# A change to a kernel

A Trainium2 kernel in raw Bass. Each change is traced through the code before it is run; then its result is given, and at the end why.

## The inputs

From the reference program:

~~~python
kernel_name = 'mk_seq_postln_d1_jaxref_r4_2717a1'
~~~

The reference program's inputs, by name, type and shape:

~~~text
L0_attn_x: float32 [16, 1024, 256]
L0_attn_Wq: float32 [256, 256]
L0_attn_bq: float32 [256]
L0_attn_Wk: float32 [256, 256]
L0_attn_bk: float32 [256]
L0_attn_Wv: float32 [256, 256]
L0_attn_bv: float32 [256]
L0_attn_Wo: float32 [256, 256]
L0_attn_bo: float32 [256]
L0_ffn_W1: float32 [1024, 256]
L0_ffn_b1: float32 [1024]
L0_ffn_W2: float32 [256, 1024]
L0_ffn_b2: float32 [256]
~~~

## The kernel

This version passes the check below. Parts that the changes do not touch are left out, as marked.

~~~python
import numpy as np
import concourse.bass as bass
from concourse import mybir
from contextlib import ExitStack
B, S, D = 16, 1024, 256
H, HD = 16, 16
F = 1024
P = 128
G = 4
HG = H // G
TQ = S // G
TL = TQ // P
TT = S // P
KC = D // P
FT = F // P
QH = 2
NQ = S // QH
STEPS = QH * TT
VW = HD + 1
PARTS = 2
TERMS = 3
ROWS = TERMS * HD
# ... lines 23 to 28 stand in the diff
EPS = 1e-5
Q_SCALE = HD ** -0.5
# ... lines 31 to 37 stand in the diff
RECIP_AT = (13, 1)
FIRST_NORM = {(2, 1): "stats 0", (2, 3): "stats 1", (3, 1): "moments 0"}
SECOND_NORM = {(0, 0): "sum 0", (0, 1): "sum 1", (0, 2): "stats 0", (0, 3): "stats 1", (1, 1): "moments 0"}
# ... lines 41 to 49 left out
    for at, table in zip(projected(b, g), PROJ_JOBS):
        if step in table:
            return "proj", at, table[step]
    if tail and step in TAIL_JOBS:
# ... lines 54 to 60 left out
    before = 4 * (STEPS - MAX_AHEAD)
# ... lines 62 to 66 left out
    at = (n + 4 * MAX_AHEAD) % (4 * STEPS)
    return b + (g + ahead) // G, (g + ahead) % G, [(at, at)]
def in_first_unit():
    before = 4 * (STEPS - MAX_AHEAD)
    parts, at = [], 0
    for n in range(before):
        p = n // 4 * 2 + n % 2
        tiles = []
# ... lines 75 to 77 left out
        parts.append(tiles)
    return parts
FIRST_TILES = in_first_unit()
def tile_of(n):
# ... lines 82 to 88 stand in the diff
        for step in END_STEPS.split(", "):
            kind, name = step.strip().split(" ", 1)
            at = quarter if kind == "new" else quarter - 1
            if 0 <= at < G:
                yield kind, at, name
def wait_used(engine, semaphore, count):
    if count > 0:
        engine.wait_ge(semaphore, count)
def build(nc, x, xt, wqk, bqk, wv, bvc, wo, bo, w1, b1, w2, b2, rope, ident, out):
# ... lines 98 to 102 left out
    AX = mybir.AxisListType
# ... lines 104 to 108 left out
    with ExitStack() as ctx:
        def sb(name, shape, dt=fp32):
            return ctx.enter_context(nc.sbuf_tensor(name, shape, dt))
        def pb(name, shape):
            return ctx.enter_context(nc.psum_tensor(name, shape, fp32))
        def sem(name):
            return ctx.enter_context(nc.semaphore(name))
        id_sb = sb("id_sb", [P, P])
        ones = sb("ones", [P, P])
        wqk_r = [sb(f"wqk_r{i}", [P, KC, 2, 2, P], fp32r) for i in range(2)]
        bqk_sb = sb("bqk_sb", [P, 2, 2])
        wv_r = [sb(f"wv_r{i}", [P, KC, D], fp32r) for i in range(2)]
        wo_sb = sb("wo_sb", [P, KC, D])
        w1_sb = sb("w1_sb", [P, KC, F], fp32r)
        w2_sb = sb("w2_sb", [P, FT, D], fp32r)
        b1_sb = sb("b1_sb", [P, FT])
        bvc_sb = sb("bvc_sb", [P, KC])
        bo_sb = sb("bo_sb", [P, D])
# ... lines 127 to 129 left out
        asum = sb("asum", [P, 2])
        thr = sb("thr", [P, 2, 2])
        xt_sb = sb("xt_sb", [P, KC, TQ])
        xt_r = [sb(f"xt_r{i}", [P, KC, TQ], fp32r) for i in range(2)]
        ev_sb = sb("ev_sb", [P, 2, TQ])
        od_sb = sb("od_sb", [P, 2, TQ])
# ... lines 136 to 139 left out
        v_st = sb("v_st", [P, G, TL, HG, VW])
        qa = [sb(f"qa{i}", [P, HALF, S], fp32r) for i in range(RING)]
        ka = [sb(f"ka{i}", [P, HALF, S], fp32r) for i in range(RING)]
        v_sb = [sb(f"v_sb{i}", [P, TT, HG, VW]) for i in range(2)]
# ... lines 144 to 150 stand in the diff
        den = sb("den", [P, H * TQ // P])
        rden = sb("rden", [P, H * TQ // P])
        att_t = sb("att_t", [P, KC, TQ])
        xn = sb("xn", [P, TL, D])
# ... lines 155 to 160 left out
        h1 = sb("h1", [P, TL, D])
        h1b = sb("h1b", [P, TL, D])
        h1_t = [sb(f"h1_t{i}", [P, KC * TQ], fp32r) for i in range(2)]
        hid = [sb(f"hid{i}", [P, 2, TQ]) for i in range(2)]
        hid_r = [sb(f"hid_r{i}", [P, FT, TQ], fp32r) for i in range(2)]
        y2 = sb("y2", [P, TL, D])
        st2 = sb("st2", [P, TL, 6])
        mv2 = sb("mv2", [P, TL, 2])
        ve2 = sb("ve2", [P, TL])
# ... lines 170 to 181 stand in the diff
            o_loaded den_loaded recip_done rd_stored rd_loaded att_done t3_ready t3_taken y_done stats_done moments_done
            var_done rstd_done h1_centred h1_done t4_ready t4_taken f_ready f_taken hid_high hid_low t4_high t6_ready t6_taken
            xn_loaded xb_done h1b_done y2_done stats2_done moments2_done var2_done rstd2_done centred res_done out_stored""".split()
        s = {n: sem(n) for n in names}
        qk_loaded = [sem(f"qk_loaded{i}") for i in range(RING)]
        v_loaded = [sem(f"v_loaded{i}") for i in range(2)]
        at_stored = [sem(f"at_stored{i}") for i in range(QH)]
        def upto(b, g, each, n):
            return b * (G * each) + (g * each + n)
        block = ctx.enter_context(nc.Block())
        QK_DMAS = 2 * 2 * TERMS
        def slot_of(b, g):
            return (b * G + g) % RING
        def loads_of(b, g):
            return ((b * G + g) // RING + 1) * 16 * QK_DMAS
# ... lines 197 to 209 stand in the diff
            cos, sin = table_of(g)
            wait_used(wait, s["roped"], upto(b, g, 2, 0))
            wait_used(wait, s["parts_done"], upto(b, g, 1, 0))
            wait.wait_ge(s["even_taken"], upto(b, g, 1, 1))
            engine.tensor_tensor(rot[:, :, 0, :], ev_sb[:, :, :], cos, ALU.mult).then_inc(s["products"], 1)
            engine.tensor_tensor(rot[:, :, 1, :], ev_sb[:, :, :], sin, ALU.mult).then_inc(s["products"], 1)
        def rotate_odd(wait, engine, b, g):
            tt = engine.tensor_tensor
            cos, sin = table_of(g)
            wait.wait_ge(s["odd_taken"], upto(b, g, 1, 1))
            tt(os_[:, :, :], od_sb[:, :, :], sin, ALU.mult).then_inc(s["products"], 1)
            tt(oc[:, :, :], od_sb[:, :, :], cos, ALU.mult).then_inc(s["products"], 1)
            wait.wait_ge(s["products"], upto(b, g, 4, 4))
# ... lines 223 to 225 left out
            tt(rot[:, :, 0, :], rot[:, :, 0, :], os_[:, :, :], ALU.subtract).then_inc(s["roped"], 1)
            tt(rot[:, :, 1, :], rot[:, :, 1, :], oc[:, :, :], ALU.add).then_inc(s["roped"], 1)
        def split(wait, engine, b, g):
            tt = engine.tensor_tensor
            wait.wait_ge(s["roped"], upto(b, g, 2, 2))
            tt(parts[:, :, :, 1, :], rot[:, :, :, :], parts[:, :, :, 0, :], ALU.subtract).then_inc(s["parts_done"], 1)
        @block.sync
        def _(sp):
            def proj_in(b, g):
                wait_used(sp, s["xt_low"], upto(b, g, 1, 0))
                sp.dma_start(xt_sb[:, :, :], xt[b].rearrange("(c p) t -> p c t", p=P)[:, :, g * TQ:(g + 1) * TQ]
                             ).then_inc(s["xt_loaded"], 16)
            def proj_out(b, g):
                sp.wait_ge(s["v_taken"], upto(b, g, 1, 1))
# ... lines 240 to 242 left out
                for i in range(2):
                    sp.dma_start(
                        qk_d[b, i].rearrange("(p e) a t -> p (e a) t", e=2)[:, :, g * TQ:(g + 1) * TQ],
                        parts[:, i].rearrange("p e a t -> p (e a) t").bitcast(fp32)).then_inc(s["parts_stored"], 16)
            def load_qk(b, g):
# ... lines 248 to 254 stand in the diff
                        for n, a in enumerate(order):
                            base = half * UPPER + n * HD
                            sp.dma_start(ring[slot_of(b, g)][base:base + HD, :, :].bitcast(fp32), rows[half, a]
                                         ).then_inc(qk_loaded[slot_of(b, g)], 16)
            def load_v(b, g):
# ... lines 260 to 266 stand in the diff
                    base = half * UPPER + ROWS
                    sp.dma_start(qa[slot_of(b, g)][base:base + MROWS, :, :].rearrange("p h t -> p (h t)").bitcast(fp32),
                                 m_d[b, g][:, half * HALF * S:(half + 1) * HALF * S]).then_inc(s["m_loaded"], 16)
            def store_attention(b, g, qh):
                sp.wait_ge(s["o_taken"], upto(b, g, QH, qh + 1))
                sp.dma_start(at_d[b, g, :, qh * NQ:(qh + 1) * NQ], at_st[qh][:, :]).then_inc(at_stored[qh], 16)
# ... lines 273 to 276 left out
            def attention_in(b, g):
                heads = at_d[b].rearrange("g (j c) s -> (g j) c s", c=P // HG)[:, :, g * TQ:(g + 1) * TQ]
                sp.wait_ge(at_stored[g // QH], upto(b, G, 16, 0))
                sp.dma_start(den[:, :], heads[:, HD, :].rearrange("h (t c) -> h t c", c=H * TQ // P)).then_inc(s["den_loaded"], 16)
                wait_used(sp, s["att_done"], upto(b, g, 1, 0))
                for c in range(KC):
                    sp.dma_start(ao[:, c, :], heads[c * H // KC:(c + 1) * H // KC, 0:HD, :]).then_inc(s["o_loaded"], 16)
                sp.wait_ge(s["recip_done"], upto(b, g, 1, 1))
                sp.dma_start(rd_d[b, g].rearrange("h (t c) -> (h t) c", c=H * TQ // P), rden[:, :]).then_inc(s["rd_stored"], 16)
# ... lines 286 to 293 left out
            def unit(b, g, tail, last, first, tail_before):
                proj = projected(b, g)
# ... lines 296 to 339 left out
            sp.wait_ge(s["rows_set"], 2 * RING)
# ... lines 341 to 356 left out
                if g > 0:
                    tail_out(B - 1, g - 1)
            tail_out(B - 1, G - 1)
# ... lines 360 to 430 stand in the diff
                    if at == 0:
                        pe.wait_ge(qk_loaded[slot_of(b, g)], loads_of(b, g))
                    pe.wait_ge(s["s1_taken"], upto(b, g, NS1, at - 1))
# ... lines 434 to 465 stand in the diff
                    last = nc.tensor.matmul(ob[32 * j:32 * j + VW, :], v_sb[g % 2][:, tt, j, :], prob[st_ % 2][:, j, :],
                                            start=(tt == 0), stop=(tt == TT - 1))
                last.then_inc(s["pv_done"], 1)
            def weigh_before(b, g, st_, first):
                if st_ > 0:
# ... lines 471 to 519 stand in the diff
            batch(1)
            for b in range(2, B - 2):
                batch(b)
# ... lines 523 to 542 stand in the diff
                wait_used(act, at_stored[qh], upto(b, g, 16, 0))
                nc.scalar.activation(at_st[qh][:, :], ob[:, :], ACT.Copy).then_inc(s["o_taken"], 1)
            def split_x(b, g):
                act.wait_ge(s["xt_loaded"], upto(b, g, 16, 16))
                wait_used(act, s["v_ready"], upto(b, g, 1, 0))
                nc.scalar.activation(xt_r[0][:, :, :], xt_sb[:, :, :], ACT.Copy).then_inc(s["xt_high"], 1)
            def proj_job(b, g, name):
                if name == "v":
                    act.wait_ge(s["v_ready"], upto(b, g, 1, 1))
                    wait_used(act, s["v_stored"], upto(b, g, 16, 0))
# ... lines 553 to 559 stand in the diff
                full = ("even", "odd")[eo]
# ... lines 561 to 581 stand in the diff
                for g in range(G):
                    for st_ in range(STEPS):
                        exps(b, g, st_, 0)
                        if st_ == TT + 1:
# ... lines 586 to 596 stand in the diff
                        if st_ == SPLIT_STEP:
                            for at in projected_next(b, g):
                                split_x(*at)
            act.wait_ge(s["weights_loaded"], 48)
            for w, raw in ((wqk_r, wqk_raw), (wv_r, wv_raw)):
                high = w[0][:, :, :, :, :].rearrange("p c i e m -> p (c i e m)") if w is wqk_r else (
                    w[0][:, :, :].rearrange("p c f -> p (c f)"))
                nc.scalar.activation(high, raw, ACT.Copy).then_inc(s["weights_high"], 1)
            nc.scalar.activation(bqk_sb[:, 0, :], bqk_sb[:, 0, :], ACT.Copy, scale=Q_SCALE).then_inc(s["bias_scaled"], 1)
            split_x(0, 0)
            act.wait_ge(s["ones_set"], 1)
            act.wait_ge(s["bias_scaled"], 1)
            for g in range(G):
# ... lines 610 to 612 left out
                if g < 2:
                    act.wait_ge(s[("w1_loaded", "w2_loaded")[g]], 16)
                    nc.scalar.activation(hid_r[g][:, :, :].rearrange("p f t -> p (f t)"),
                                         prob[g][:, :, :].rearrange("p h q -> p (h q)"),
                                         ACT.Abs, accum_out=asum[:, g:g + 1]).then_inc(s["abs_summed"], 1)
# ... lines 618 to 629 left out
        def _(dve):
            def maximum(b, g, tiles):
                for at, n in tiles:
                    j, qt, kh = tile_of(n)
                    if at == 0:
                        wait_used(dve, s["max_done"], upto(b, g, 1, 0))
                    dve.wait_ge(s["s1_ready"], upto(b, g, NS1, at + 1))
                    nc.vector.reduce_max(mxp[:, kh, j * TT + qt:j * TT + qt + 1], ms[at % 2][:, :], AX.X
                                         ).then_inc(s["s1_taken"], 1)
# ... lines 639 to 654 stand in the diff
                    dve.wait_ge(s["stats" + tag], upto(b, g, TL, tl))
                nc.vector.bn_stats(stats[:, tl, :], src[:, tl, :]).then_inc(s["stats" + tag], 1)
            def moments_of(b, g, stats, moments, var, tag):
                nc.vector.bn_aggr(moments[:, 0, :], stats[:, 0, :]).then_inc(s["moments" + tag], 1)
                dve.wait_ge(s["moments" + tag], upto(b, g, TL, 1))
                dve.wait_ge(s["stats" + tag], upto(b, g, TL, 2))
                nc.vector.tensor_scalar(var[:, 0:1], moments[:, 0, 1:2], EPS, None, ALU.add).then_inc(s["var" + tag], 1)
                nc.vector.bn_aggr(moments[:, 1, :], stats[:, 1, :]).then_inc(s["moments" + tag], 1)
# ... lines 663 to 679 stand in the diff
                    return
                kind, tl = step.split()[0], int(step.split()[-1])
                if kind == "sum":
                    wait_used(dve, s["h1_done"], upto(b, g, 1, 0))
# ... lines 684 to 688 left out
            def second_norm(b, g, step, end=False):
                if step is None:
                    return
# ... lines 692 to 698 stand in the diff
                    moments_of(b, g, st2, mv2, ve2, "2_done")
            def batch(b, tail=True, last=False, tail_before=True):
                for g in range(G):
                    nxt = not (last and g == G - 1)
                    before = b - 1 + (g - 1) // G, (g - 1) % G
                    for st_ in range(STEPS):
                        for part in range(4):
# ... lines 706 to 710 left out
                            if tail:
                                first_norm(b - 1, g, FIRST_NORM.get((st_, part)))
                            if nxt and (st_, part) == LOW_MAXIMA_AT:
                                take_low_maxima(b + (g + 1) // G, (g + 1) % G)
# ... lines 715 to 721 stand in the diff
                                elif name == "t4":
                                    take_low_parts(*at)
                                elif name == "t3":
                                    first_norm(*at, "sum 0")
                                    first_norm(*at, "sum 1")
            nc.vector.memset(ob[:, :], 0.0).then_inc(s["ob_zero"], 1)
            nc.vector.memset(v_st[:, :, :, :, :].rearrange("p g t h c -> p (g t h c)"), 1.0)
            nc.vector.memset(ones[:, :], 1.0).then_inc(s["ones_set"], 1)
            for n, (w, raw) in enumerate(((wqk_r, wqk_raw), (wv_r, wv_raw))):
# ... lines 731 to 733 left out
                nc.vector.tensor_tensor(low, raw, high, ALU.subtract).then_inc(s["weights_low"], 1)
            dve.wait_ge(s["ones_set"], 1)
            dve.wait_ge(s["rope_loaded"], 16)
            for g in range(G):
                rotate_even(dve, nc.vector, 0, g)
# ... lines 739 to 745 stand in the diff
            dve.wait_ge(s["thr_half"], 2)
            nc.vector.tensor_scalar(thr[:, 1, :], thr[:, 0, :], -1.0, None, ALU.mult).then_inc(s["thresholds_set"], 1)
            dve.wait_ge(s["thresholds_set"], 1)
            for i, w in enumerate((w1_sb, w2_sb)):
                raw = prob[i][:, :, :].rearrange("p h q -> p (h q)")
                below = hid_r[0][:, :, :].rearrange("p f t -> p (f t)")
                if i:
                    dve.wait_ge(s["ternary_done"], i)
                nc.vector.tensor_scalar(below, raw, thr[:, 1, i:i + 1], None, ALU.is_lt).then_inc(s["signs_done"], 1)
# ... lines 755 to 771 stand in the diff
            batch(1, tail_before=False)
            for b in range(2, B - 2):
# ... lines 774 to 789 left out
        def _(pool):
            def add_bias(b, g, src_done, n, src, bias, dst, used, done):
                pool.wait_ge(s[src_done], n)
                wait_used(pool, s[used], upto(b, g, TL, 0))
                for tl in range(TL):
                    last = nc.gpsimd.tensor_tensor(dst[:, tl, :], src[:, tl, :], bias[:, :], ALU.add)
# ... lines 796 to 818 left out
                nc.gpsimd.tensor_tensor(att_t[:, :, :], ao[:, :, :], ar[:, :, :], ALU.mult).then_inc(s["att_done"], 1)
# ... lines 820 to 837 left out
            def unit(b, g, tail, tail_before):
                proj = projected(b, g)
# ... lines 840 to 901 left out
    one = np.float32(1.0)
# ... lines 903 to 908 left out
def kernel(**inputs):
# ... lines 910 to 935 left out
    args = [nc.dram_tensor(n, v.shape, mybir.dt.from_np(v.dtype), kind="ExternalInput").ap() for n, v in arrays.items()]
    args.append(nc.dram_tensor("out", (B, S, D), mybir.dt.float32, kind="ExternalOutput").ap())
# ... lines 938 to 940 left out
~~~

## The check

Each version is built for the chip and then run in the instruction-level simulator with its race detector on. The run must end, and the outputs must be finite and agree with the reference within bounds. A version can fail by a data race, a semaphore race, a deadlock, NaN or inf, wrong values, a read of memory that it has not written, or a refusal by the build. The simulator fills memory that was never written with NaN and refuses most reads of bytes that still belong to an earlier tile. The race detector takes semaphore waits and drains, with what follows from them, as order. Queue order serves between TensorE's matmuls and transposes, except in the row-tile case below; on another engine it does not order a compute instruction's write after an earlier compute instruction's read, whatever the distance. It also counts as data races, when nothing orders them, two engines on one PSUM bank and 32-partition quadrant, reads included; two matmuls from different row tiles of one tiling mode into one bank and quadrant; and two Pool instructions in which different Q7 cores both read or both write the same 16 partitions, the cores being counted from each operand's start partition. A wait on an engine's compute instruction covers its earlier compute instructions. Most reads of SBUF or PSUM bytes last written under another tensor's name are refused, padding included.

## Change 1, to the kernel above

~~~diff
--- before.py
+++ after.py
@@ -23,6 +23,7 @@
 MROWS = 2
 UPPER = P // 2
 RING = 3
+SC_BANKS = 3
 HALF = HG // 2
 Q_PARTS = [0, 0, 1]
 K_PARTS = [0, 1, 0]
@@ -31,7 +32,7 @@
 NS1 = HG * TT * 2
 MAX_AHEAD = 8
 PROJ_JOBS = [{2: "e", 3: "o", 4: "v"}, {10: "e", 11: "o", 12: "v"}]
-TAIL_JOBS = {1: "t3", 6: "t4", 7: "f0", 9: "f1", 10: "f2", 11: "f3", 13: "g0", 15: "g1"}
+TAIL_JOBS = {1: "t3", 6: "t4", 7: "f0", 9: "f1", 10: "f2", 11: "f3", 12: "g0", 13: "g1", 14: "g2", 15: "g3"}
 MX_STEP = 8
 SPLIT_STEP = 13
 SECOND_SPLIT_STEP = 6
@@ -82,7 +83,7 @@
     k, upper = n // 4, n % 4 < 2
     return HALF * upper + k // TT, k % TT, n % 2
 END_STEPS = """new recip 0, new t3, old f0, new sum 0, old f1, new sum 1, new stats 0, old f2, new stats 1, new moments 0, old f3,
-               old g0, old g1, new t4, after sum 0, after sum 1, after stats 0, after stats 1,
+               old g0, old g1, old g2, old g3, new t4, after sum 0, after sum 1, after stats 0, after stats 1,
                after moments 0""".replace("\n", " ")
 def end_steps():
     for quarter in range(G + 1):
@@ -144,7 +145,7 @@
         prob = [sb(f"prob{i}", [P, HG, NQ]) for i in range(2)]
         at_st = [sb(f"at_st{i}", [P, NQ]) for i in range(QH)]
         mxp = sb("mxp", [P, 2, HG * TT])
-        mx = sb("mx", [P, HG * TT])
+        mx = sb("mx", [P, P])
         nm = sb("nm", [HG * TT, MROWS, P], fp32r)
         ao = sb("ao", [P, KC, TQ])
         ar = sb("ar", [P, KC, TQ])
@@ -170,12 +171,12 @@
         rstd2 = sb("rstd2", [P, TL])
         wqk_raw = rot[:, :, :, :].rearrange("p i a t -> p (i a t)")
         wv_raw = os_[:, :, :].rearrange("p i t -> p (i t)")
-        sc = [pb(f"sc{i}", [P, 2, NQ]) for i in range(2)]
+        sc = [pb(f"sc{i}", [P, NQ]) for i in range(SC_BANKS)]
         ms = [pb(f"ms{i}", [P, 512]) for i in range(2)]
         ob = pb("ob", [P, NQ])
-        job = pb("job", [P, 512])
+        job = [pb(f"job{i}", [P, 512]) for i in range(2)]
         names = """weights_loaded weights_high weights_low xt_high xt_low rope_loaded bias_scaled bias_spread bias_ready bias_folded consts_loaded w1_loaded w2_loaded abs_summed sums_ready thresholds_set thr_half signs_done ternary_done
-            ones_set rows_set powers_set xt_loaded even_ready even_taken odd_ready odd_taken v_ready v_taken roped products
+            ones_set mx_set halves_done rows_set powers_set xt_loaded even_ready even_taken odd_ready odd_taken v_ready v_taken roped products
             rotated parts_done parts_stored v_stored
             m_stored m_loaded s1_ready s1_taken max_done mx_ready high_done mx_taken
             s2_ready exp_done pv_done o_taken ob_zero
@@ -197,13 +198,14 @@
         def operand(ring, b, g, j, rows):
             base = j // HALF * UPPER
             return ring[slot_of(b, g)][base:base + rows, j % HALF, :]
-        def bank_of(name, end):
+        def banks_of(name, end):
             if end and name[0] == "f":
-                pair = int(name[1]) % 2
-                return f"sc{pair}", sc[pair][:, 0, :]
+                return ((sc[0], sc[1]), (sc[2], ms[1]))[int(name[1]) % 2]
             if end and name[0] == "g":
-                return "ms0", ms[0][:, :]
-            return "job", job[:, :]
+                return ms[0], ob
+            return job
+        def half_of(tokens, half):
+            return tokens[:, :].rearrange("p (k h i) -> p k h i", h=2, i=UPPER)[:, :, half, :]
         def table_of(g):
             return (cs_sb[:, i, g * TQ:(g + 1) * TQ].unsqueeze(1).broadcast_to([P, 2, TQ]) for i in range(2))
         def rotate_even(wait, engine, b, g):
@@ -248,7 +250,7 @@
                 if g == 0:
                     sp.wait_ge(s["v_stored"], upto(b, G, 16, 0))
                     sp.wait_ge(s["parts_stored"], upto(b, G, 32, 0))
-                wait_used(sp, s["s2_ready"], upto(b, g, 2 * STEPS, (1 - RING) * 2 * STEPS))
+                wait_used(sp, s["s2_ready"], upto(b, g, HG * STEPS, (1 - RING) * HG * STEPS))
                 for i, ring, order in ((1, ka, K_PARTS), (0, qa, Q_PARTS)):
                     rows = qk_d[b, i, g * HG * HD:(g + 1) * HG * HD].rearrange("(u h r) a t -> u a r h t", u=2, r=HD)
                     for half in range(2):
@@ -260,7 +262,7 @@
                 sp.dma_start(v_sb[g % 2][:, :, :, :].rearrange("p t h c -> p (t h c)"), v_d[b, g]
                              ).then_inc(v_loaded[g % 2], 16)
             def move_maxima(b, g):
-                sp.wait_ge(s["mx_taken"], upto(b, g, 1, 1))
+                sp.wait_ge(s["mx_taken"], upto(b, g, 2, 2))
                 sp.dma_start(m_d[b, g].rearrange("m (r c) -> r m c", c=P), nm[:, :, :].bitcast(fp32)).then_inc(s["m_stored"], 16)
                 sp.wait_ge(s["m_stored"], upto(b, g, 16, 16))
                 for half in range(2):
@@ -360,71 +362,87 @@
             sp.wait_ge(s["out_stored"], 16 * B * G)
         @block.tensor
         def _(pe):
-            def proj_job(b, g, kind, bank_free):
-                if kind == "e":
-                    pe.wait_ge(s["xt_low"], upto(b, g, 1, 1))
-                for what, n in bank_free:
-                    wait_used(pe, s[what], n)
-                terms = [(c, wp, xp) for c in range(KC) for wp, xp in ((0, 0), (1, 0), (0, 1))]
-                for i in range(2):
-                    for n, (c, wp, xp) in enumerate(terms):
-                        ends = {"start": n == 0, "stop": n == len(terms) - 1}
+            halves = [0]
+            def in_halves(banks, terms, phase, first=True, last=True, turn=0):
+                if phase == 1:
+                    pe.wait_ge(s["halves_done"], halves[0])
+                for n, pair in enumerate(terms):
+                    for half in range(2):
+                        out_ = half ^ phase ^ turn
+                        stationary, moving = pair[out_]
+                        rows = slice(half * UPPER, (half + 1) * UPPER)
+                        done = nc.tensor.matmul(banks[out_], stationary[rows], moving[rows],
+                                                start=(first and phase == 0 and n == 0),
+                                                stop=(last and phase == 1 and n == len(terms) - 1))
+                if phase == 0:
+                    halves[0] += 1
+                    done.then_inc(s["halves_done"], 1)
+                return done
+            def proj_job(b, g, kind, phase, bank_free):
+                if phase == 0:
+                    if kind == "e":
+                        pe.wait_ge(s["xt_low"], upto(b, g, 1, 1))
+                    for what, n in bank_free:
+                        wait_used(pe, s[what], n)
+                terms = []
+                for c in range(KC):
+                    for wp, xp in ((0, 0), (1, 0), (0, 1)):
                         if kind == "v":
-                            last = nc.tensor.matmul(job[:, i * D:(i + 1) * D], xt_r[xp][:, c, i * P:(i + 1) * P],
-                                                    wv_r[wp][:, c, :], **ends)
+                            terms.append([(xt_r[xp][:, c, i * P:(i + 1) * P], wv_r[wp][:, c, :]) for i in range(2)])
                         else:
-                            last = nc.tensor.matmul(job[:, i * TQ:(i + 1) * TQ], wqk_r[wp][:, c, i, "eo".index(kind), :],
-                                                    xt_r[xp][:, c, :], **ends)
+                            terms.append([(wqk_r[wp][:, c, i, "eo".index(kind), :], xt_r[xp][:, c, :]) for i in range(2)])
+                last = in_halves([bank[:, 0:TQ] for bank in job], terms, phase)
                 full = {"e": "even", "o": "odd", "v": "v"}[kind]
+                if phase == 0:
+                    return bank_free
                 last.then_inc(s[full + "_ready"], 1)
                 return [(full + "_taken", upto(b, g, 1, 1))]
-            def tail_job(b, g, name, bank_free, end=False):
-                bank = bank_of(name, end)[1]
+            def tail_job(b, g, name, phase, bank_free, end=False):
+                banks = [bank[:, 0:TQ] for bank in banks_of(name, end)]
+                if phase == 0:
+                    if name == "t3":
+                        pe.wait_ge(s["att_done"], upto(b, g, 1, 1))
+                    elif name == "t4":
+                        pe.wait_ge(s["h1_done"], upto(b, g, 1, 1))
+                    elif name == "f0":
+                        pe.wait_ge(s["t4_taken"], upto(b, g, 2, 2))
+                    elif name[0] == "g":
+                        pe.wait_ge(s["hid_low"], upto(b, g, FT // 2, int(name[1]) + 1))
+                    for what, n in bank_free:
+                        wait_used(pe, s[what], n)
+                if name == "t4":
+                    if phase == 1:
+                        return bank_free
+                    for n in range(KC * TL):
+                        for half in range(2):
+                            rows = slice(half * UPPER, (half + 1) * UPPER)
+                            last = nc.tensor.transpose(banks[half][:, n * UPPER:(n + 1) * UPPER],
+                                                       h1[rows, n % TL, n // TL * P:(n // TL + 1) * P], id_sb[rows, rows])
+                    last.then_inc(s["t4_ready"], 1)
+                    return [("t4_taken", upto(b, g, 2, 2))]
+                n = int(name[1])
                 if name == "t3":
-                    pe.wait_ge(s["att_done"], upto(b, g, 1, 1))
-                elif name == "t4":
-                    pe.wait_ge(s["h1_done"], upto(b, g, 1, 1))
-                elif name == "f0":
-                    pe.wait_ge(s["t4_taken"], upto(b, g, 1, 1))
-                for what, n in bank_free:
-                    wait_used(pe, s[what], n)
-                if name == "t4":
-                    for c in range(KC):
-                        for tl in range(TL):
-                            last = nc.tensor.transpose(bank[:, c * TQ + tl * P:c * TQ + (tl + 1) * P],
-                                                       h1[:, tl, c * P:(c + 1) * P], id_sb[:, :])
-                    last.then_inc(s["t4_ready"], 1)
-                    return [("t4_taken", upto(b, g, 1, 1))]
-                if name == "t3":
-                    for tl in range(TL):
-                        for c in range(KC):
-                            last = nc.tensor.matmul(bank[:, tl * D:(tl + 1) * D], att_t[:, c, tl * P:(tl + 1) * P],
-                                                    wo_sb[:, c, :], start=(c == 0), stop=(c == KC - 1))
-                    last.then_inc(s["t3_ready"], 1)
-                    return [("t3_taken", upto(b, g, TL, TL))]
-                n = int(name[1])
-                if name[0] == "f":
-                    for i in range(2):
-                        f = 2 * n + i
-                        for c in range(KC):
-                            for part in range(2):
-                                last = nc.tensor.matmul(
-                                    bank[:, i * TQ:(i + 1) * TQ], w1_sb[:, c, f * P:(f + 1) * P],
-                                    h1_t[part][:, c * TQ:(c + 1) * TQ],
-                                    start=(c == 0 and part == 0), stop=(c == KC - 1 and part == 1))
-                    last.then_inc(s["f_ready"], 1)
-                    return [("f_taken", upto(b, g, FT // 2, n + 1))]
-                for f in range(FT):
-                    if n == 0 and f % 2 == 0:
-                        pe.wait_ge(s["hid_low"], upto(b, g, FT // 2, f // 2 + 1))
-                    for part in range(2):
-                        last = nc.tensor.matmul(bank[:, n * D:(n + 1) * D], hid_r[part][:, f, n * P:(n + 1) * P],
-                                                w2_sb[:, f, :], start=(f == 0 and part == 0),
-                                                stop=(f == FT - 1 and part == 1))
-                if n == 1:
-                    last.then_inc(s["t6_ready"], 1)
-                    return [("t6_taken", upto(b, g, TL, TL))]
-                return []
+                    terms = [[(att_t[:, c, tl * P:(tl + 1) * P], wo_sb[:, c, :]) for tl in range(TL)] for c in range(KC)]
+                    last = in_halves(banks, terms, phase)
+                    ready, free = "t3_ready", [("t3_taken", upto(b, g, TL, TL))]
+                elif name[0] == "f":
+                    terms = [[(w1_sb[:, c, f * P:(f + 1) * P], h1_t[part][:, c * TQ:(c + 1) * TQ]) for f in (2 * n, 2 * n + 1)]
+                             for c in range(KC) for part in range(2)]
+                    last = in_halves(banks, terms, phase)
+                    ready, free = "f_ready", [("f_taken", upto(b, g, FT // 2, n + 1))]
+                else:
+                    terms = [[(hid_r[part][:, f, tl * P:(tl + 1) * P], w2_sb[:, f, :]) for tl in range(TL)]
+                             for f in (2 * n, 2 * n + 1) for part in range(2)]
+                    last = in_halves(banks, terms, phase, n == 0, n == FT // 2 - 1, n % 2)
+                    ready, free = "t6_ready", [("t6_taken", upto(b, g, TL, TL))]
+                if phase == 0 or name in ("g0", "g1", "g2"):
+                    return [] if name[0] == "g" else bank_free
+                last.then_inc(s[ready], 1)
+                return free
+            def whole(job_, *args):
+                for phase in range(2):
+                    free = job_(*args[:3], phase, *args[3:])
+                return free
             def maximum(b, g, tiles):
                 for at, n in tiles:
                     j, qt, kh = tile_of(n)
@@ -434,32 +452,34 @@
                     nc.tensor.matmul(ms[at % 2][:, :], operand(qa, b, g, j, ROWS)[:, qt * P:(qt + 1) * P],
                                      operand(ka, b, g, j, ROWS)[:, kh * 512:(kh + 1) * 512], start=True, stop=True
                                      ).then_inc(s["s1_ready"], 1)
-            def transpose_maxima(b, g, name, bank_free):
+            def transpose_maxima(b, g, name, phase, bank_free):
+                if phase == 1:
+                    return bank_free
                 for what, n in bank_free:
                     wait_used(pe, s[what], n)
                 pe.wait_ge(s["max_done"], upto(b, g, 1, 1))
-                nc.tensor.transpose(job[0:HG * TT, 0:P], mx[:, :], id_sb[:, :]).then_inc(s["mx_ready"], 1)
-                return [("mx_taken", upto(b, g, 1, 1))]
-            def scores(b, g, st_, pair, first, tiles):
+                for half in range(2):
+                    rows = slice(half * UPPER, (half + 1) * UPPER)
+                    last = nc.tensor.transpose(job[half][:, 0:UPPER], mx[rows, :], id_sb[rows, rows])
+                last.then_inc(s["mx_ready"], 1)
+                return [("mx_taken", upto(b, g, 2, 2))]
+            def scores(b, g, st_, j, tiles):
                 qh, tt = st_ // TT, st_ % TT
-                if st_ == 0 and pair == 0:
+                n = 4 * st_ + j
+                if n == 0:
                     pe.wait_ge(s["m_loaded"], upto(b, g, 32, 32))
-                if not (first and g == 0 and st_ == 0):
-                    pe.wait_ge(s["exp_done"], upto(b, g, 2 * STEPS, 2 * st_ + pair - 1))
-                for i in range(2):
-                    j = 2 * pair + i
-                    last = nc.tensor.matmul(sc[pair][:, i, :], operand(ka, b, g, j, ROWS + MROWS)[:, tt * P:(tt + 1) * P],
-                                            operand(qa, b, g, j, ROWS + MROWS)[:, qh * NQ:(qh + 1) * NQ], start=True, stop=True)
-                    if i == 1:
-                        last.then_inc(s["s2_ready"], 1)
-                    maximum(*tiles[i])
+                wait_used(pe, s["exp_done"], upto(b, g, HG * STEPS, n + 1 - SC_BANKS))
+                nc.tensor.matmul(sc[upto(b, g, HG * STEPS, n) % SC_BANKS][:, :], operand(ka, b, g, j, ROWS + MROWS)[:, tt * P:(tt + 1) * P],
+                                 operand(qa, b, g, j, ROWS + MROWS)[:, qh * NQ:(qh + 1) * NQ], start=True, stop=True
+                                 ).then_inc(s["s2_ready"], 1)
+                maximum(*tiles)
             def weigh(b, g, st_):
                 qh, tt = st_ // TT, st_ % TT
                 if st_ == 0:
                     pe.wait_ge(v_loaded[g % 2], b * 32 + (g // 2 + 1) * 16)
                     if b == 0 and g == 0:
                         pe.wait_ge(s["ob_zero"], 1)
-                pe.wait_ge(s["exp_done"], upto(b, g, 2 * STEPS, 2 * st_ + 2))
+                pe.wait_ge(s["exp_done"], upto(b, g, HG * STEPS, HG * (st_ + 1)))
                 if tt == 0:
                     wait_used(pe, s["o_taken"], upto(b, g, QH, qh))
                 for j in range(HG):
@@ -471,49 +491,53 @@
                     weigh(b, g, st_ - 1)
                 elif not (first and g == 0):
                     weigh(b + (g - 1) // G, (g - 1) % G, STEPS - 1)
-            def run(job_, free):
+            def run(job_, phase, free):
                 stage, at, name = job_
-                return {"mx": transpose_maxima, "proj": proj_job, "tail": tail_job}[stage](*at, name, free)
+                return {"mx": transpose_maxima, "proj": proj_job, "tail": tail_job}[stage](*at, name, phase, free)
             def batch(b, tail=True, last=False, first=False):
-                free = [("mx_taken", upto(b, 0, 1, 1))] + ([("t6_taken", upto(b, 0, TL, -G * TL))] if tail else [])
+                free = [("mx_taken", upto(b, 0, 2, 2))] + ([("t6_taken", upto(b, 0, TL, -G * TL))] if tail else [])
                 for g in range(G):
                     nxt = not (last and g == G - 1)
                     for st_ in range(STEPS):
                         job_ = job_at(b, g, st_, tail, nxt)
                         tiles = [maximum_tiles(b, g, 4 * st_ + n, last) for n in range(4)]
-                        scores(b, g, st_, 0, first, tiles[0:2])
+                        scores(b, g, st_, 0, tiles[0])
                         if job_:
-                            free = run(job_, free)
-                            scores(b, g, st_, 1, first, tiles[2:4])
+                            free = run(job_, 0, free)
+                        scores(b, g, st_, 1, tiles[1])
+                        if not job_:
                             weigh_before(b, g, st_, first)
-                        else:
+                        scores(b, g, st_, 2, tiles[2])
+                        if job_:
+                            free = run(job_, 1, free)
+                        scores(b, g, st_, 3, tiles[3])
+                        if job_:
                             weigh_before(b, g, st_, first)
-                            scores(b, g, st_, 1, first, tiles[2:4])
             pe.wait_ge(s["ones_set"], 1)
             pe.wait_ge(s["weights_low"], 2)
             free = []
             for g in range(G):
                 for name in ("e", "o", "v"):
-                    free = proj_job(0, g, name, free)
+                    free = whole(proj_job, 0, g, name, free)
             pe.wait_ge(s["v_taken"], G)
             pe.wait_ge(s["abs_summed"], 2)
-            nc.tensor.matmul(job[:, 0:2], ones[:, :], asum[:, :], start=True, stop=True).then_inc(s["sums_ready"], 1)
+            nc.tensor.matmul(job[0][:, 0:2], ones[:, :], asum[:, :], start=True, stop=True).then_inc(s["sums_ready"], 1)
             pe.wait_ge(qk_loaded[0], loads_of(0, 0))
-            for n in range(NS1 // 2):
-                if n >= 2:
-                    pe.wait_ge(s["s1_taken"], 2 * (n - 1))
-                for kh in range(2):
-                    nc.tensor.matmul(sc[n % 2][:, kh, :], operand(qa, 0, 0, n // TT, ROWS)[:, n % TT * P:(n % TT + 1) * P],
-                                     operand(ka, 0, 0, n // TT, ROWS)[:, kh * 512:(kh + 1) * 512], start=True, stop=True
-                                     ).then_inc(s["s1_ready"], 1)
+            for n in range(NS1):
+                wait_used(pe, s["s1_taken"], n + 1 - SC_BANKS)
+                j, qt, kh = tile_of(n)
+                nc.tensor.matmul(sc[n % SC_BANKS][:, :], operand(qa, 0, 0, j, ROWS)[:, qt * P:(qt + 1) * P],
+                                 operand(ka, 0, 0, j, ROWS)[:, kh * 512:(kh + 1) * 512], start=True, stop=True
+                                 ).then_inc(s["s1_ready"], 1)
             pe.wait_ge(s["s1_taken"], NS1)
             pe.wait_ge(s["consts_loaded"], 96)
             pe.wait_ge(s["bias_spread"], KC)
             pe.wait_ge(s["thr_half"], 1)
             for c in range(KC):
-                last = nc.tensor.matmul(job[:, 0:D], y2[:, c, 0:P], wo_sb[:, c, :], start=(c == 0), stop=(c == KC - 1))
+                last = nc.tensor.matmul(job[0][:, 0:D], y2[:, c, 0:P], wo_sb[:, c, :], start=(c == 0), stop=(c == KC - 1))
             last.then_inc(s["bias_ready"], 1)
-            transpose_maxima(0, 0, "mx", [("bias_folded", 1)])
+            pe.wait_ge(s["mx_set"], 1)
+            transpose_maxima(0, 0, "mx", 0, [("bias_folded", 1)])
             pe.wait_ge(s["ternary_done"], 2)
             pe.wait_ge(s["rows_set"], 2 * RING)
             batch(0, tail=False, first=True)
@@ -523,20 +547,22 @@
             batch(B - 2)
             batch(B - 1, last=True)
             weigh(B - 1, G - 1, STEPS - 1)
-            pe.wait_ge(s["exp_done"], B * G * 2 * STEPS)
+            pe.wait_ge(s["exp_done"], B * G * HG * STEPS)
             pe.wait_ge(s["s1_taken"], B * G * NS1)
-            frees = {"job": [("t6_taken", upto(B - 1, 0, TL, 0))]}
+            pe.wait_ge(s["o_taken"], B * G * QH)
+            frees = {job[0].name: [("t6_taken", upto(B - 1, 0, TL, 0))]}
             for kind, g, name in end_steps():
                 if name[0] in "tfg" and name[1].isdigit():
-                    bank = bank_of(name, True)[0]
-                    frees[bank] = tail_job(B - 1, g, name, frees.get(bank, []), True)
+                    bank = banks_of(name, True)[0].name
+                    frees[bank] = whole(tail_job, B - 1, g, name, frees.get(bank, []), True)
         @block.scalar
         def _(act):
-            def exps(b, g, st_, pair):
-                act.wait_ge(s["s2_ready"], upto(b, g, 2 * STEPS, 2 * st_ + pair + 1))
-                if pair == 0 and not (b == 0 and g == 0 and st_ < 2):
+            def exps(b, g, st_, j):
+                n = 4 * st_ + j
+                act.wait_ge(s["s2_ready"], upto(b, g, HG * STEPS, n + 1))
+                if j == 0 and not (b == 0 and g == 0 and st_ < 2):
                     act.wait_ge(s["pv_done"], upto(b, g, STEPS, st_ - 1))
-                nc.scalar.activation(prob[st_ % 2][:, 2 * pair:2 * pair + 2, :], sc[pair][:, :, :], ACT.Exp
+                nc.scalar.activation(prob[st_ % 2][:, j, :], sc[upto(b, g, HG * STEPS, n) % SC_BANKS][:, :], ACT.Exp
                                      ).then_inc(s["exp_done"], 1)
             def take_outputs(b, g, qh):
                 act.wait_ge(s["pv_done"], upto(b, g, STEPS, (qh + 1) * TT))
@@ -553,7 +579,7 @@
                     for tl in range(TL):
                         done = nc.scalar.activation(
                             v_st[:, :, tl, :, 0:HD],
-                            job[:, tl * D:(tl + 1) * D].rearrange("p (g h c) -> p g h c", g=G, h=HG), ACT.Copy)
+                            job[tl][:, 0:D].rearrange("p (g h c) -> p g h c", g=G, h=HG), ACT.Copy)
                     done.then_inc(s["v_taken"], 1)
                     return
                 eo = "eo".index(name)
@@ -561,21 +587,23 @@
                 act.wait_ge(s[full + "_ready"], upto(b, g, 1, 1))
                 wait_used(act, s["products"], upto(b, g, 4, 0))
                 for i in range(2):
-                    done = nc.scalar.activation((ev_sb, od_sb)[eo][:, i, :], job[:, i * TQ:(i + 1) * TQ], ACT.Identity,
+                    done = nc.scalar.activation((ev_sb, od_sb)[eo][:, i, :], job[i][:, 0:TQ], ACT.Identity,
                                                 bias=bqk_sb[:, i, eo:eo + 1], scale=(Q_SCALE, 1.0)[i])
                 done.then_inc(s[full + "_taken"], 1)
             def tail_job(b, g, name, end=False):
-                bank = bank_of(name, end)[1]
+                banks = banks_of(name, end)
                 if name == "t4":
                     act.wait_ge(s["t4_ready"], upto(b, g, 1, 1))
-                    nc.scalar.activation(h1_t[0][:, :], bank[:, :], ACT.Copy).then_inc(s["t4_high"], 1)
+                    for half in range(2):
+                        nc.scalar.activation(half_of(h1_t[0], half), banks[half][:, 0:TQ].rearrange("p (k i) -> p k i", i=UPPER),
+                                             ACT.Copy).then_inc(s["t4_high"], 1)
                 if name[0] == "f":
                     n = int(name[1])
                     act.wait_ge(s["f_ready"], upto(b, g, FT // 2, n + 1))
                     wait_used(act, s["hid_low"], upto(b, g, FT // 2, n - 1))
                     for i in range(2):
                         f = 2 * n + i
-                        done = nc.scalar.activation(hid[n % 2][:, i, :], bank[:, i * TQ:(i + 1) * TQ], ACT.Relu,
+                        done = nc.scalar.activation(hid[n % 2][:, i, :], banks[i][:, 0:TQ], ACT.Relu,
                                                     bias=b1_sb[:, f:f + 1])
                     done.then_inc(s["f_taken"], 1)
             def batch(b, tail=True, first=False):
@@ -586,11 +614,13 @@
                             take_outputs(b, g, 0)
                         if st_ == 1 and not (first and g == 0):
                             take_outputs(b + (g - 1) // G, (g - 1) % G, 1)
+                        exps(b, g, st_, 1)
+                        exps(b, g, st_, 2)
                         job_ = job_at(b, g, st_, tail, False)
                         if job_:
                             stage, at, name = job_
                             {"proj": proj_job, "tail": tail_job}[stage](*at, name)
-                        exps(b, g, st_, 1)
+                        exps(b, g, st_, 3)
                         if st_ == SECOND_SPLIT_STEP:
                             for at in projected(b, g)[1:]:
                                 split_x(*at)
@@ -639,16 +669,19 @@
             def combine(b, g):
                 dve.wait_ge(s["s1_taken"], upto(b, g, NS1, NS1))
                 wait_used(dve, s["mx_ready"], upto(b, g, 1, 0))
-                nc.vector.tensor_tensor(mx[:, :], mxp[:, 0, :], mxp[:, 1, :], ALU.max).then_inc(s["max_done"], 1)
+                nc.vector.tensor_tensor(mx[:, 0:HG * TT], mxp[:, 0, :], mxp[:, 1, :], ALU.max).then_inc(s["max_done"], 1)
             def take_maxima(b, g):
                 dve.wait_ge(s["mx_ready"], upto(b, g, 1, 1))
                 wait_used(dve, s["m_stored"], upto(b, g, 16, 0))
-                nc.vector.tensor_scalar(nm[:, 0, :], job[0:HG * TT, 0:P], -1.0, None, ALU.mult
-                                        ).then_inc(s["high_done"], 1)
+                for half in range(2):
+                    nc.vector.tensor_scalar(nm[:, 0, half * UPPER:(half + 1) * UPPER], job[half][0:HG * TT, 0:UPPER], -1.0, None,
+                                            ALU.mult).then_inc(s["high_done"], 1)
             def take_low_maxima(b, g):
-                dve.wait_ge(s["high_done"], upto(b, g, 1, 1))
-                nc.vector.scalar_tensor_tensor(out=nm[:, 1, :], in0=job[0:HG * TT, 0:P], scalar=-1.0, in1=nm[:, 0, :],
-                                               op0=ALU.mult, op1=ALU.subtract).then_inc(s["mx_taken"], 1)
+                for half in range(2):
+                    dve.wait_ge(s["high_done"], upto(b, g, 2, half + 1))
+                    queries = slice(half * UPPER, (half + 1) * UPPER)
+                    nc.vector.scalar_tensor_tensor(out=nm[:, 1, queries], in0=job[half][0:HG * TT, 0:UPPER], scalar=-1.0,
+                                                   in1=nm[:, 0, queries], op0=ALU.mult, op1=ALU.subtract).then_inc(s["mx_taken"], 1)
             def statistics(b, g, tl, src_done, src, stats, tag):
                 dve.wait_ge(s[src_done], upto(b, g, TL, tl + 1))
                 if tl:
@@ -663,17 +696,18 @@
                 dve.wait_ge(s["moments" + tag], upto(b, g, TL, 2))
                 nc.vector.tensor_scalar(var[:, 1:2], moments[:, 1, 1:2], EPS, None, ALU.add).then_inc(s["var" + tag], 1)
             def take_low_parts(b, g):
-                dve.wait_ge(s["t4_high"], upto(b, g, 1, 1))
-                nc.vector.tensor_tensor(h1_t[1][:, :], job[:, :], h1_t[0][:, :], ALU.subtract
-                                        ).then_inc(s["t4_taken"], 1)
+                for half in range(2):
+                    dve.wait_ge(s["t4_high"], upto(b, g, 2, half + 1))
+                    nc.vector.tensor_tensor(half_of(h1_t[1], half), job[half][:, 0:TQ].rearrange("p (k i) -> p k i", i=UPPER),
+                                            half_of(h1_t[0], half), ALU.subtract).then_inc(s["t4_taken"], 1)
             def invert(b, g):
                 dve.wait_ge(s["den_loaded"], upto(b, g, 16, 16))
                 wait_used(dve, s["rd_stored"], upto(b, g, 16, 0))
                 nc.vector.reciprocal(rden[:, :], den[:, :]).then_inc(s["recip_done"], 1)
-            def add_residual(b, g, tl, product, other_done, other, dst, bank):
+            def add_residual(b, g, tl, product, other_done, other, dst, banks):
                 dve.wait_ge(s[product + "_ready"], upto(b, g, 1, 1))
                 dve.wait_ge(s[other_done], upto(b, g, 1, 1))
-                nc.vector.tensor_tensor(dst[:, tl, :], bank[:, tl * D:(tl + 1) * D], other[:, tl, :], ALU.add
+                nc.vector.tensor_tensor(dst[:, tl, :], banks[tl][:, 0:D], other[:, tl, :], ALU.add
                                         ).then_inc(s[product + "_taken"], 1)
             def first_norm(b, g, step):
                 if step is None:
@@ -692,7 +726,7 @@
                 kind, tl = step.split()[0], int(step.split()[-1])
                 if kind == "sum":
                     wait_used(dve, s["out_stored"], upto(b, g, 16, 0))
-                    add_residual(b, g, tl, "t6", "h1b_done", h1b, y2, bank_of("g7", end)[1])
+                    add_residual(b, g, tl, "t6", "h1b_done", h1b, y2, banks_of("g3", end))
                 elif kind == "stats":
                     statistics(b, g, tl, "t6_taken", y2, st2, "2_done")
                 else:
@@ -715,7 +749,7 @@
                             if (st_, part) == RECIP_AT and prepared(b, g)[0] >= 0:
                                 invert(*prepared(b, g))
                             job_ = job_at(b, g, st_, tail, nxt)
-                            if part == 1 and job_:
+                            if part == (1 if job_ and job_[2] == "mx" else 2) and job_:
                                 stage, at, name = job_
                                 if stage == "mx":
                                     take_maxima(*at)
@@ -739,7 +773,7 @@
                 rotate_odd(dve, nc.vector, 0, g)
                 split(dve, nc.vector, 0, g)
             dve.wait_ge(s["sums_ready"], 1)
-            nc.vector.tensor_scalar(thr[:, 1, :], job[:, 0:2], 1.0 / (D * F), EPS, ALU.mult, ALU.add
+            nc.vector.tensor_scalar(thr[:, 1, :], job[0][:, 0:2], 1.0 / (D * F), EPS, ALU.mult, ALU.add
                                     ).then_inc(s["thr_half"], 1)
             dve.wait_ge(s["thr_half"], 1)
             nc.vector.tensor_scalar(thr[:, 0, :], thr[:, 1, :], 0.5, None, ALU.mult).then_inc(s["thr_half"], 1)
@@ -755,17 +789,19 @@
                 dve.wait_ge(s["signs_done"], i + 1)
                 nc.vector.scalar_tensor_tensor(out=w[:, :, :].rearrange("p c f -> p (c f)"), in0=raw, scalar=thr[:, 0, i:i + 1], in1=below,
                                                op0=ALU.is_gt, op1=ALU.subtract).then_inc(s["ternary_done"], 1)
-            for n in range(NS1 // 2):
-                dve.wait_ge(s["s1_ready"], 2 * n + 2)
-                nc.vector.reduce_max(mxp[:, 0, n:n + 1], sc[n % 2][:, :, :], AX.XY).then_inc(s["s1_taken"], 2)
-            dve.wait_ge(s["s1_taken"], NS1)
-            nc.vector.tensor_copy(mx[:, :], mxp[:, 0, :]).then_inc(s["max_done"], 1)
+            nc.vector.memset(mx[:, :], 0.0).then_inc(s["mx_set"], 1)
+            dve.wait_ge(s["mx_set"], 1)
+            for n in range(NS1):
+                j, qt, kh = tile_of(n)
+                dve.wait_ge(s["s1_ready"], n + 1)
+                nc.vector.reduce_max(mxp[:, kh, j * TT + qt:j * TT + qt + 1], sc[n % SC_BANKS][:, :], AX.X).then_inc(s["s1_taken"], 1)
+            combine(0, 0)
             dve.wait_ge(s["consts_loaded"], 96)
             for c in range(KC):
                 nc.vector.tensor_scalar(y2[:, c, 0:P], ones[:, :], bvc_sb[:, c:c + 1], None, ALU.mult
                                         ).then_inc(s["bias_spread"], 1)
             dve.wait_ge(s["bias_ready"], 1)
-            nc.vector.tensor_tensor(bo_sb[:, :], job[:, 0:D], bo_sb[:, :], ALU.add).then_inc(s["bias_folded"], 1)
+            nc.vector.tensor_tensor(bo_sb[:, :], job[0][:, 0:D], bo_sb[:, :], ALU.add).then_inc(s["bias_folded"], 1)
             take_maxima(0, 0)
             take_low_maxima(0, 0)
             batch(0, tail=False, tail_before=False)
~~~

### Trace

1. The hunks in order.
 - Constants: `SC_BANKS = 3`; `TAIL_JOBS` gets g0..g3 at steps 12..15.
 - `END_STEPS` lists four g jobs.
 - `mx` grows from [P, 32] to [P, P].
 - PSUM: `sc` becomes 3 × [P, 512] and `job` becomes two banks. New semaphores are `mx_set` and `halves_done`.
 - `banks_of` returns a pair of tensors; `half_of` is new.
 - SP: thresholds on `s2_ready` and `mx_taken`.
 - PE: `in_halves`, phases, `whole`, one score bank per head, new preamble maxima, new end.
 - ACT: one exp per head, job after exp 2, t4 high parts in two halves.
 - DVE: maxima, t4 and sums by bank; jobs taken at part 2 except mx; preamble maxima per tile.

2. Space. PSUM: sc 3 + ms 2 + ob 1 + job 2 = 8 banks of 2 KiB, exactly the eight per partition. In SBUF `mx` adds 384 bytes per partition. The large printed tensors (qa and ka 48 KiB, prob 16, hid_r 16, w1 and w2 16) stay well under the limit.

3. `in_halves` and row tiles. Do rows 0-63 and 64-127 write one bank unordered? In phase 0, turn 0, half 0 writes bank 0 and half 1 writes bank 1. Phase 1 swaps them after `pe.wait_ge(s["halves_done"], halves[0])`. The increment sits on the last matmul of phase 0, and a wait covers earlier ones. The k-th job waits for k, only PE increments, and no second phase 0 lies between a job's phases. The swap is ordered.

4. The g chain. g0 phase 1 sends half 0 to bank 1 and half 1 to bank 0. g1 has turn 1, so its phase 0 sends half 0 to 0^0^1 = 1, the same mapping. g1 phase 1 swaps after a wait, and g2 phase 0 (turn 0) matches that. `start` appears only at g0 phase 0 n=0, on each bank by its own half; `stop` only at g3 phase 1. Each bank holds one group, and a start clears only its own bank. Every bank sums both row halves for `pair[out_]`, so each product is complete. The weights f = 2n, 2n+1 cover FT = 8.

5. Score banks. Global index n uses `sc[n % 3]` and waits `exp_done` ≥ n-2, so exp n-3 is done. For n = 3 that is 1, the exp of bank 0; in unit 1, n = 64 waits 62, exp 61, and 61 % 3 = 64 % 3 = 1. ACT waits `s2_ready` ≥ n+1, then reads the same bank. PE against ACT and row tile against row tile are ordered. `load_qk` waits (u-2)·64, the end of unit u-3, the last user of the ring slot.

6. Deadlock inside a step. PE issues s0, phase 0, s1, s2, phase 1, s3, weigh. ACT issues e0, e1, e2, job, e3. The job needs phase 1, which needs s2; s2 needs the previous step's e3. s3 needs e0. `weigh` needs 4·st exps, all from earlier steps. In step 9, `weigh(8)` needs `o_taken`, taken by ACT before e1, with `pv_done` 8 from step 8. No cycle appears.

7. g jobs against `hid_low`. g0 at step 12 waits for 1. Could that come too early? ACT's f2 at step 10 already waits `hid_low` ≥ 1 before its e3, and f3 at step 11 waits for 2, so those counts were needed sooner. g2 and g3 wait for 3 and 4 at steps 14 and 15, where the old g0 wanted all four by 13. This is looser than before.

8. mx. PE transposes `mx[rows, :]` ([64, 128]) with `id_sb[rows, rows]` to `job[half][:, 0:64]`, full M = 128. Columns 32..127 come from the memset; PE waits `mx_set`, and DVE waits it before `combine`. `nm[r, half*64+i]` receives mx[half*64+i, r], as it should. `high_done` and `mx_taken` rise by 2, and their printed waits use 2. DVE's low-maxima instruction has one PSUM input, which the Trainium skill's PSUM page allows.

9. mx timing. PE now runs the transposes before tile 1 of step 8, formerly after it. With `before` = 32, the needed tiles look to end at n = 31 (step 7). The line that calls `combine` in `batch` is left out. If it stood after tile 33, PE and DVE would both block; at the end of step 7 they do not. Nothing printed places it late. Other jobs are taken at part 2, after tile 2, and PE issues tile 2 before phase 1, so that fits.

10. t4. n = c·2+tl goes to columns n·64 of bank `half`; `half_of` splits 512 as (4, 2, 64), which agrees. ACT reads bank half, increments `t4_high`, and DVE waits 2u+half+1 before reading that bank: one engine per bank at a time. `f0` waits `t4_taken` 2 per unit. PE's two row tiles write different banks.

11. `whole` and t4 at the end. Phase 0 returns `t4_taken`, but phase 1 is called with the original `args[3:]` and returns that `bank_free`, so `whole` hands back the old list. `frees[job[0].name]` stays at `t3_taken` of quarter q. Does t3 of quarter q+1 overwrite `job` while ACT or DVE reads t4? The order is new recip, new t3, old f0, so f0's wait comes too late to help. t3 also waits `att_done` of q+1. Pool's product needs `ar`, which comes from `rd_d`, stored after `recip_done` of q+1. `END_STEPS` puts that recip after "new t4" of q, so DVE's invert follows `take_low_parts(q)`, and that itself waited on both `t4_high`. A wait on invert covers the earlier DVE reads. The order holds transitively, as far as the printed list shows; DVE's end loop and the `ar` load are left out.

12. In `batch` the phase 0 result is passed into phase 1, so `t4_taken` and `mx_taken` survive there. g0 returns [] and g3 returns `t6_taken`, on which the next t3 waits.

13. End banks. Before the end PE waits all exps, `s1_taken` and `o_taken`, freeing sc, ms and ob. f0/f2 use sc0 and sc1, f1/f3 use sc2 and ms1, each with its own `frees` key. g uses ms0 and ob; the next g0 waits `t6_taken`. DVE sums read `banks_of("g3", True)`, the same pair.

14. Preamble. 64 tiles go over three banks, PE waiting n-2 taken; DVE writes `mxp[kh, j*8+qt]` for every tile by `tile_of`, so `combine` reads written bytes. `job[0]` is reused for sums, bias and mx, gated by `v_taken`, `thr_half` and `bias_folded`. job[1] was last read for v, before `v_taken`.

15. Weighing: nothing certain fails. The riskiest access is the end's t3 write into `job` after t4, closed by the `att_done` chain through `recip_done`. The residue is the unseen `combine` position and the unseen end loop. The forecast is a pass.

Verdict before the run: it passes the check (chance of passing: 77 in 100).

### Result

The version passed the check. It also gave the right result on a Trainium2 chip.

## Why change 1 passed

A near version failed with a data race:

~~~text
PsumBankConflict: PSUM bank conflict (core 0): PE WRITE(job1) and the earlier PE WRITE(job1) both use PSUM bank 7, partitions 0-31, and nothing orders them: the earlier instruction is PE instruction #400 and engine PE is only synchronized with PE instructions through #388. PSUM collision: two Tensor Engine matmuls from different row tiles (stationary operands at SBUF partitions 64 and 0, tiling mode 64x128) write the same PSUM bank quadrant (partitions 0-127 and 0-127) without ordering. The PE array runs different row tiles of one tiling mode concurrently; on trn2 this is NRT error 1004 (PSUM_COLLISION) at 4 or more fp32 columns per matmul and silently wrong sums at 1-2 columns.
[cut]
~~~

From that version to this one (the hunks that bear on the fault; 9 others are left out):

~~~diff
--- before.py
+++ after.py
@@ -363,8 +363,11 @@
         @block.tensor
         def _(pe):
-            def in_halves(banks, terms, phase, first=True, last=True):
+            halves = [0]
+            def in_halves(banks, terms, phase, first=True, last=True, turn=0):
+                if phase == 1:
+                    pe.wait_ge(s["halves_done"], halves[0])
                 for n, pair in enumerate(terms):
                     for half in range(2):
-                        out_ = half ^ phase
+                        out_ = half ^ phase ^ turn
                         stationary, moving = pair[out_]
                         rows = slice(half * UPPER, (half + 1) * UPPER)
@@ -372,4 +375,7 @@
                                                 start=(first and phase == 0 and n == 0),
                                                 stop=(last and phase == 1 and n == len(terms) - 1))
+                if phase == 0:
+                    halves[0] += 1
+                    done.then_inc(s["halves_done"], 1)
                 return done
             def proj_job(b, g, kind, phase, bank_free):
@@ -428,18 +434,13 @@
                     terms = [[(hid_r[part][:, f, tl * P:(tl + 1) * P], w2_sb[:, f, :]) for tl in range(TL)]
                              for f in (2 * n, 2 * n + 1) for part in range(2)]
-                    last = in_halves(banks, terms, phase, n == 0, n == FT // 2 - 1)
+                    last = in_halves(banks, terms, phase, n == 0, n == FT // 2 - 1, n % 2)
                     ready, free = "t6_ready", [("t6_taken", upto(b, g, TL, TL))]
                 if phase == 0 or name in ("g0", "g1", "g2"):
-                    return last, [] if name[0] == "g" else bank_free
+                    return [] if name[0] == "g" else bank_free
                 last.then_inc(s[ready], 1)
-                return last, free
-            halves = [0]
+                return free
             def whole(job_, *args):
                 for phase in range(2):
-                    last, free = job_(*args[:3], phase, *args[3:])
-                    if phase == 0 and args[2] != "t4":
-                        halves[0] += 1
-                        last.then_inc(s["halves_done"], 1)
-                        pe.wait_ge(s["halves_done"], halves[0])
+                    free = job_(*args[:3], phase, *args[3:])
                 return free
             def maximum(b, g, tiles):
~~~

The likeliest break is inside one job. Phase 0 of `in_halves` sends stationary rows 0-63 to bank 0 and rows 64-127 to bank 1; phase 1 swaps them. Both row tiles thus write each bank, and PE queue order does not cover different row tiles. That rule stands in the Trainium skill's PSUM page, which leaves the ordering to software, and in the message.

Two things keep it. `pe.wait_ge(s["halves_done"], halves[0])` opens phase 1, after `done.then_inc(s["halves_done"], 1)` on the last matmul of phase 0. And `turn` (`n % 2`) lets g1 start with the mapping that g0 ended on, so the g chain, whose inner jobs have no taken wait, needs no order there.

The near version had the increment and wait only in `whole`, which serves the preamble and the end. Jobs in `batch` go through `run`, which calls each phase alone, so they swapped banks with nothing between. The message shows this: two PE writes of job1, stationary operands at partitions 64 and 0, synchronized only through #388. It names no job; likely it is the first projection in `batch(0, tail=False, first=True)`. A fault from the missing `turn` alone was not run.

The trace in hindsight. The forecast was right. Step 3 decided it, with step 4 for the g chain: the wait at phase 1 and the `turn` mapping are what the near version lacked inside `batch`. Recounted: `exp_done` 62 at n = 64, the (u-2)·64 ring wait, eight PSUM banks, 384 added bytes, and `hid_low` 1 to 4 all agree with the code. Step 9 rested on the left-out call of `combine` and the body of `maximum_tiles`; step 11 on DVE's end loop and the `ar` load. The pass settles for the checker that these unseen lines bring neither deadlock nor race.

To carry over. When a contraction is split into two row tiles that swap PSUM banks, check on every call path, not only in a wrapper, that a completion wait or an explicit drain stands between one tile's last write to a bank and the other's first, or that the mapping stays the same across the seam.
